# A change to a kernel

A Trainium2 kernel in Tile. Each change is traced through the code before it is run; then its result is given, and at the end why.

## The inputs

From the reference program:

~~~python
kernel_name = 'mk_conv_seq_d4_conv_nchw128_8b2629'
~~~

The reference program's inputs, by name, type and shape:

~~~text
x: float32 [4, 128, 64, 64]
L0_conv_Wq: float32 [128, 128]
L0_conv_bq: float32 [128]
L0_conv_Wk: float32 [128, 128]
L0_conv_bk: float32 [128]
L0_conv_Wv: float32 [128, 128]
L0_conv_bv: float32 [128]
L0_conv_gamma: float32 [1]
L1_conv_w_shift1: float32 [128, 128, 3, 3]
L1_conv_w_add1: float32 [128, 128, 3, 3]
L1_conv_bn1_gamma: float32 [128]
L1_conv_bn1_beta: float32 [128]
L1_conv_w_shift2: float32 [128, 128, 3, 3]
L1_conv_w_add2: float32 [128, 128, 3, 3]
L1_conv_bn2_gamma: float32 [128]
L1_conv_bn2_beta: float32 [128]
L2_conv_ln1_w: float32 [128]
L2_conv_ln2_w: float32 [128]
L2_conv_dw_w: float32 [64, 1, 3, 3]
L2_conv_dw_b: float32 [64]
L2_conv_qkvl_w: float32 [128, 64, 1, 1]
L2_conv_qkvl_b: float32 [128]
L2_conv_fc1_w: float32 [512, 128, 1, 1]
L2_conv_fc1_b: float32 [512]
L2_conv_pos_w: float32 [512, 1, 3, 3]
L2_conv_pos_b: float32 [512]
L2_conv_fc2_w: float32 [128, 512, 1, 1]
L2_conv_fc2_b: float32 [128]
L3_conv_illumination: float32 [2, 1, 32, 32]
L3_conv_gradient: float32 [2, 1, 32, 32]
L3_conv_illum_w: float32 [1, 129, 1, 1]
L3_conv_illum_b: float32 [1]
L3_conv_rms_w: float32 [128]
L3_conv_in_proj_w: float32 [512, 128]
L3_conv_conv_w: float32 [256, 1, 4]
L3_conv_conv_b: float32 [256]
L3_conv_x_proj_w: float32 [40, 256]
L3_conv_dt_proj_w: float32 [256, 8]
L3_conv_dt_proj_b: float32 [256]
L3_conv_A_log: float32 [256, 16]
L3_conv_A_b_log: float32 [256, 16]
L3_conv_D_param: float32 [256]
L3_conv_out_proj_w: float32 [128, 256]
L3_conv_ln_w: float32 [128]
L3_conv_ln_b: float32 [128]
L3_conv_alpha: float32 []
L3_conv_gamma: float32 []
~~~

## The kernel

This version passes the check below. Parts that the changes do not touch are left out, as marked.

~~~python
import math
from contextlib import ExitStack
from itertools import chain, islice
import concourse.bass as bass
import concourse.tile as tile
from concourse import mybir
from concourse._compat import with_exitstack
from concourse.masks import make_identity
F32 = mybir.dt.float32
BF16 = mybir.dt.bfloat16
U32 = mybir.dt.uint32
I32 = mybir.dt.int32
AF = mybir.ActivationFunctionType
ALU = mybir.AluOpType
AX = mybir.AxisListType
PSUM = bass.MemoryType.PSUM
DRAM = bass.MemoryType.DRAM
P = 128
B = 4
# ... lines 20 to 24 left out
NB = N // BK
RB = BK // W
TAPS = 9
# ... lines 28 to 32 left out
def rows(ap):
    return ap.rearrange("p (r w) -> p r w", w=W)
# ... lines 35 to 37 left out
    def __init__(self, nc, pool):
        self.pool = pool
        self.ident = pool.tile([P, P], F32, name="ident")
        make_identity(nc, self.ident)
        self.ones = pool.tile([P, P], F32, name="ones")
        nc.vector.memset(self.ones, 1.0)
        self.mean = pool.tile([P, P], F32, name="mean")
        nc.vector.memset(self.mean, 1.0 / P)
        self.eps = pool.tile([P, 1], F32, name="eps")
        nc.vector.memset(self.eps, 1e-5)
        self.one_col = pool.tile([P, 1], F32, name="one_col")
        nc.vector.memset(self.one_col, 1.0)
    def ln_and_exp(self, tc):
        tc.keep_in_program_order(tc.nc.scalar.preload_act_table_set("natural_log_exp_and_others"))
    def rstd(self, nc, out, var):
        nc.scalar.activation(out, var, AF.Ln, bias=self.eps)
        nc.scalar.activation(out, out, AF.Exp, scale=-0.5)
# ... lines 55 to 124 left out
        def largest(u):
            pt = ps_w.tile([P, 4, P], F32, tag="w", name=f"pt{u}")
            for t in range(4):
                nc.tensor.transpose(pt[:, t, :], unit[u, "mx"][:, bass.ts(t, P)], cm.ident)
            m4 = sb.tile([P, 4], F32, tag="m4", name=f"m4_{u}")
            nc.vector.tensor_reduce(m4, pt, AX.X, ALU.max)
            dg = sb.tile([P, 4, P], F32, tag="dg", bufs=1, name=f"dg{u}")
            for t in range(4):
                nc.vector.tensor_scalar(dg[:, t, :], cm.ident, m4[:, t : t + 1], None, ALU.mult)
            unit[u, "dg"] = dg
# ... lines 135 to 143 left out
                unit[u, "sum"] = sb.tile([P, BK], F32, tag="ssum", name=f"ssum{u}")
                nc.gpsimd.tensor_tensor(unit[u, "sum"], ets[u, 0], at, ALU.add)
            elif j > 1:
                nc.gpsimd.tensor_tensor(unit[u, "sum"], unit[u, "sum"], at, ALU.add)
# ... lines 148 to 155 left out
            nc.tensor.matmul(psm, cm.ones, unit[u, "sum"], start=True, stop=True)
# ... lines 157 to 169 left out
        for _ in keys_and_values(0):
# ... lines 171 to 173 left out
        units = B * NB
# ... lines 175 to 204 left out
    pw = sb.tile(flat, F32, tag="qp", name=f"{name}_pw")
# ... lines 206 to 215 left out
def quantized(tc, pool, w_shift, tag):
    nc = tc.nc
    powers = pool.tile([P, TAPS, P], BF16, name=f"{tag}wq")
    with tc.tile_pool(name=f"{tag}q", bufs=1) as qp:
        ws = qp.tile([P, TAPS * P], F32, name=f"{tag}ws")
        nc.sync.dma_start(ws, w_shift)
        wqs = qp.tile([P, TAPS * P], F32, name=f"{tag}wqf")
        quantize(nc, qp, ws, wqs, tag)
        nc.vector.tensor_copy(powers.rearrange("p t o -> p (t o)"), wqs)
    return powers
def thirds(tc, pool, x, name, bufs=2):
    nc, then = tc.nc, tc.keep_in_program_order
    parts = [pool.tile(x.shape, BF16, tag=f"third{i}", bufs=bufs, name=f"{name}_{i}") for i in range(3)]
    for i in range(2):
        then(nc.scalar.copy(parts[i], x))
        then(nc.vector.tensor_tensor(x if i == 0 else parts[2], x, parts[i], ALU.subtract))
    return parts
def shifted(tc, out, powers, parts, t):
    y, x = divmod(t, 3)
    for i, part in enumerate(parts):
        tc.keep_in_program_order(tc.nc.tensor.matmul(
            out, powers[:, t, :], part[:, y : y + RB, x : x + W],
            start=(t + i == 0), stop=(t == TAPS - 1 and i == 2),
        ))
# ... lines 240 to 242 left out
GROUPS = BK // P
TC = TAPS * P // 3
class Sparse:
    def __init__(self, tc, cm, ctx, w_add, tag, thirds=True):
        self.tc, self.cm, self.tag = tc, cm, tag
# ... lines 248 to 250 left out
        self.wa = cp.tile([P, TAPS * P], F32, name=f"{tag}wa")
# ... lines 252 to 263 left out
        nc.vector.tensor_reduce(self.high, self.wa, AX.X, ALU.max, negate=True)
        self.low = cp.tile([P, 1], F32, name=f"{tag}low")
        nc.vector.tensor_reduce(self.low, self.wa, AX.X, ALU.min, negate=True)
# ... lines 267 to 278 left out
        self.before = cp.tile([P, P], F32, name=f"{tag}before")
        nc.vector.tensor_scalar(self.before, self.place, self.lane, 1.0, ALU.subtract, ALU.is_gt)
        self.crowded = cp.tile([P, B * N // P], F32, name=f"{tag}crowded")
# ... lines 282 to 297 left out
        with tc.tile_pool(name=f"{tag}e", bufs=1) as ep, tc.tile_pool(name=f"{tag}ep", bufs=1, space=PSUM) as pp:
# ... lines 299 to 328 left out
        def pool(name, bufs, **kw):
            return ctx.enter_context(self.tc.tile_pool(name=f"{self.tag}{name}", bufs=bufs, **kw))
        self.tp = pool("t", 1)
        self.kp = pool("q", 2)
        self.rp, self.rings = pool("r", r_bufs), (r_bufs, r_bufs)
        self.lp = pool("l", 1)
# ... lines 335 to 337 left out
        self.ps_o = pool("po", 2, space=PSUM)
        self.ps_c = pool("pc", 1, space=PSUM)
# ... lines 340 to 343 left out
        nc, then, u = self.tc.nc, self.tc.keep_in_program_order, f"{self.tag}{q}"
        shape = [P, BK]
# ... lines 346 to 359 left out
        nc, then, u = self.tc.nc, self.tc.keep_in_program_order, f"{self.tag}{q}"
# ... lines 361 to 368 left out
        nc, then, u = self.tc.nc, self.tc.keep_in_program_order, f"{self.tag}{q}"
        small, data = [P, GROUPS], [P, GROUPS, TOP]
        def new(shape, name, dtype=F32):
# ... lines 372 to 378 left out
        count = new(small, "count")
        then(nc.vector.tensor_reduce(count, away.rearrange("p (j k) -> p j k", k=P), AX.X, ALU.add))
        then(nc.vector.tensor_scalar(count, count, 1.0 / FAR, float(P), ALU.mult, ALU.add))
        full = new(small, "full")
# ... lines 383 to 385 left out
        pb = self.ps_c.tile([P, 2, GROUPS], F32, tag="cv", name=f"pbase{u}")
        then(nc.tensor.matmul(pb[:, 0, :], self.before, full, start=True, stop=False, skip_group_check=True))
        then(nc.tensor.matmul(pb[:, 1, :], self.cm.ones, full, start=False, stop=True, skip_group_check=True))
        at, where = new(data, "at8"), new(data, "where", U32)
# ... lines 390 to 394 left out
        crowded = self.crowded[:, GROUPS * q : GROUPS * (q + 1)]
        then(nc.vector.tensor_scalar(crowded, pb[:, 1, :], float(P), None, ALU.is_gt))
        base = new(small, "base")
# ... lines 398 to 419 left out
        pl = self.ps_c.tile([P, GROUPS, FIELDS], F32, tag="cv", name=f"plist{u}")
# ... lines 421 to 427 left out
        for _ in range(AFTER):
            yield
        value, of = self.kp.tile(small, F32, tag="value", name=f"value{u}"), new([P, GROUPS, 2], "of")
# ... lines 431 to 447 left out
        nc, then, u = self.tc.nc, self.tc.keep_in_program_order, f"{self.tag}{q}"
        n, nw = len(ranks), BK // size
        hot = self.kp.tile([P, n, BK], F32, tag=f"hot{tag}", bufs=bufs, name=f"hot{tag}{u}")
        at = self.kp.tile([P, n, nw], F32, tag=f"at{tag}", bufs=bufs, name=f"at{tag}{u}")
        step = 2
        for l0 in range(0, n, step):
            m = min(step, n - l0)
            hp = self.kp.tile([P, step, BK], F32, tag="hp", bufs=1, name=f"hp{tag}{u}_{l0}")
# ... lines 456 to 467 left out
        nc, then, u = self.tc.nc, self.tc.keep_in_program_order, f"{self.tag}{q}"
        sp = self.tp.tile([P, BK], F32, tag="t0", name=f"sp{u}")
        then(nc.vector.scalar_tensor_tensor(sp, below, 1.0, v, ALU.subtract, ALU.mult))
        yield
        pt = self.ps_c.tile([P, GROUPS], F32, tag="cv", name=f"ptot{u}")
# ... lines 473 to 477 left out
        for _ in range(AFTER):
            yield
        total = self.kp.tile([P, GROUPS], F32, tag="total", name=f"total{u}")
        then(nc.vector.tensor_copy(total, pt))
        yield total
    def distance(self, on_act, at, name, weights=None):
        nc, then = self.tc.nc, self.raw
# ... lines 485 to 514 left out
        nc, then = self.tc.nc, self.tc.keep_in_program_order
        ts = self.op.tile([P, TAPS * P], F32, tag="ts", name=f"ts{self.tag}{name}")
# ... lines 517 to 544 left out
def sparse_adder(tc, cm, sp, x_d, wqs, stats, counts, p_d, y_d, tag):
    nc = tc.nc
    then = tc.keep_in_program_order
    with ExitStack() as ctx:
# ... lines 549 to 552 left out
        def fetch(q):
            if q >= blocks:
                return None
            b, k = divmod(q, NB)
            t = xin_pool.tile([P, RB + 2, HP], F32, tag="xin", name=f"{tag}xin{q}")
            then(nc.gpsimd.memset(t[:, :, 0:HP:HP - 1], 0.0))
            if k == 0:
                then(nc.gpsimd.memset(t[:, 0, 1 : 1 + W], 0.0))
            if k == NB - 1:
                then(nc.gpsimd.memset(t[:, RB + 1, 1 : 1 + W], 0.0))
            lo, hi = max(RB * k - 1, 0), min(RB * (k + 1) + 1, H)
            at = lo - (RB * k - 1)
            nc.sync.dma_start(t[:, at : at + hi - lo, 1 : 1 + W], rows(x_d[b])[:, lo:hi, :])
            return t
        near_ranks = [float(l + 1) for l in range(S_NEAR)]
        xins, parts, ready = {q: fetch(q) for q in range(2)}, {}, {}
# ... lines 569 to 572 left out
        def convolved(q):
            xins[q + 2] = fetch(q + 2)
            here = parts.pop(q)
            b, k = divmod(q, NB)
            pc = sp.ps_c.tile([P, BK], F32, tag="cv", name=f"{tag}pc{q}")
            for t in range(TAPS):
                shifted(tc, pc, wqs, here, t)
                yield
            split(q + 1)
            yield
            for _ in range(AFTER):
                yield
            v = pp.tile([P, BK], F32, tag="p", name=f"{tag}p{q}")
            then(nc.vector.tensor_scalar(v, pc, -1.0, None, ALU.mult))
            nc.sync.dma_start(p_d[b, :, bass.ts(k, BK)], v)
            yield v
# ... lines 589 to 613 left out
        for _ in found(0):
            pass
        groups = blocks * GROUPS
# ... lines 617 to 623 left out
        steps, due = iter(()), 0.0
        for m in range(groups):
# ... lines 626 to 631 left out
            def beside(of):
                nonlocal due
                for waits in list(ripe):
                    waits[0] -= 1
                    if waits[0] == 0:
                        finished(*waits[1:])
                        ripe.remove(waits)
                due += of * 88.0 / per
                while due >= 1.0:
                    due -= 1.0
                    next(steps, None)
# ... lines 643 to 645 left out
            for l in range(S_NEAR):
# ... lines 647 to 652 left out
                if l == 1 and waiting is not None:
# ... lines 654 to 657 left out
            waiting = (m, t, total[:, j : j + 1])
        combined(*waiting)
        for _, b, k in ripe:
            finished(b, k)
def sparse_rest(tc, cm, sp, left, stats, p_d, y_d, tag):
    nc = tc.nc
    F = 4
    with ExitStack() as ctx:
        bp = ctx.enter_context(tc.tile_pool(name=f"{tag}b", bufs=1))
        base = bp.tile([P, F], F32, name=f"{tag}base")
        for l in range(F):
            nc.vector.memset(base[:, l : l + 1], float(1 + l))
        with tc.For_i(0, left, F):
            with ExitStack() as inner_ctx:
# ... lines 672 to 674 left out
                for q in range(B * NB):
# ... lines 676 to 680 left out
                    of = sp.crowded[:, GROUPS * q : GROUPS * (q + 1)].unsqueeze(2).broadcast_to([P, GROUPS, P])
# ... lines 682 to 699 left out
SPAN = N + P
PLAN = (
# ... lines 702 to 705 left out
)
HELD = tuple(dense + len(packed) for dense, packed in PLAN)
MOST = max(HELD)
# ... lines 709 to 714 stand in the diff
    def __init__(self, rings):
        self.rings = rings
        self.start()
    def start(self):
        self.at = [0.0, 0.0]
        self.tensor = 0.0
        self.free = ([], [])
        self.made = []
# ... lines 723 to 738 left out
    def next(self):
        ends = []
        for e in range(2):
            ring, free = self.rings[e], self.free[e]
            nth = len(free) + sum(f == e for f in self.made) - ring
            late = free[nth] if nth >= 0 else 0.0
            ends.append(max(self.at[e], late) + self.MAKE[e])
        e = 1 if ends[1] < ends[0] else 0
        self.at[e] = ends[e]
        return e
# ... lines 749 to 753 left out
class Paced:
    def __init__(self, tc, pace):
        self.of, self.pace = tc, pace
    def __getattr__(self, name):
        return getattr(self.of, name)
# ... lines 759 to 764 stand in the diff
        self.pace = Pace(RINGS)
        self.tc = Paced(tc, self.pace)
        nc = tc.nc
        self.rows_d, self.taps_d, self.every_d = rows_d, taps_d, every_d
        cp = ctx.enter_context(tc.tile_pool(name=f"{tag}z", bufs=1))
        self.ones = cp.tile([P, P], BF16, name=f"{tag}ones")
# ... lines 771 to 781 left out
        self.minus = cp.tile([P, 1], F32, name=f"{tag}minus")
# ... lines 783 to 797 left out
        self.bad = cp.tile([P, B * MOST], F32, name=f"{tag}bad")
        nc.vector.memset(self.bad, 0.0)
        with tc.tile_pool(name=f"{tag}f", bufs=1) as fp:
# ... lines 801 to 809 left out
    def pools(self, ctx):
        def pool(name, bufs, **kw):
            return ctx.enter_context(self.tc.tile_pool(name=f"{self.tag}{name}", bufs=bufs, **kw))
        self.bp = pool("b", 4)
        self.qp = pool("q", 1)
        self.xp = pool("x", 2)
# ... lines 816 to 822 stand in the diff
        self.ps_t = pool("pt", 5, space=PSUM)
        self.ps_o = pool("po", 2, space=PSUM)
        self.ps_c = pool("pc", 1, space=PSUM)
# ... lines 826 to 833 stand in the diff
        groups = N // P
        def fetch(k):
            t = self.xp.tile([P, RB + 2, HP], F32, tag="xin", name=f"xin{u}_{k}")
            then(nc.gpsimd.memset(t[:, :, 0:HP:HP - 1], 0.0))
            if k == 0:
                then(nc.gpsimd.memset(t[:, 0, 1 : 1 + W], 0.0))
            if k == NB - 1:
                then(nc.gpsimd.memset(t[:, RB + 1, 1 : 1 + W], 0.0))
            lo, hi = max(RB * k - 1, 0), min(RB * (k + 1) + 1, H)
            at = lo - (RB * k - 1)
# ... lines 844 to 850 stand in the diff
        classes, state = [], {"rank": None}
        def flagged(i, pc):
            v = self.ap.tile([P, BK], F32, tag="v", name=f"v{u}_{i}")
            then(nc.scalar.activation(v, pc, AF.Identity, scale=-1.0))
            flags = []
            for name, at, op in (("some", 0.0, ALU.not_equal), ("within", self.low, ALU.is_lt), ("over", self.high, ALU.is_le)):
                f = self.ap.tile([P, BK], BF16, tag=name, name=f"{name}{u}_{i}")
                if flags:
                    then(nc.vector.scalar_tensor_tensor(f, v, at, flags[0], op, ALU.mult))
                else:
# ... lines 861 to 882 stand in the diff
                rank, self.line, cls, 0.0 if i == 0 else state["rank"][:, BK - 1 : BK], ALU.mult, ALU.add
            ))
            state["rank"] = rank
# ... lines 886 to 944 stand in the diff
        then(nc.vector.tensor_copy(base, pb[:, 0:1]))
        whole = self.lp.tile([P, 1], I32, tag="a_whole", name=f"whole{u}")
        then(nc.vector.tensor_copy(whole, base))
        then(nc.vector.tensor_scalar(whole, whole, 127, None, ALU.bitwise_and))
        low = self.lp.tile([P, 1], F32, tag="a_low", name=f"low{u}")
        then(nc.vector.tensor_copy(low, whole))
# ... lines 951 to 957 stand in the diff
            then(nc.tensor.matmul(
# ... lines 959 to 968 stand in the diff
        then(nc.vector.tensor_copy(self.number[s], to))
        then(nc.vector.tensor_scalar(self.inside_held[s], to, float(HELD[s] * P - 1), None, ALU.min))
        away = self.lp.tile([P, groups], F32, tag="a_away", name=f"away{u}")
        then(nc.vector.tensor_scalar(away, to, 0.5, 1e6, ALU.is_lt, ALU.mult))
        target = self.qp.tile([P, groups], I32, tag="target", name=f"target{u}")
        then(nc.vector.tensor_tensor(target, to, away, ALU.add))
        yield
        key = f"rows{u}"
        for g in range(groups):
            i, j = divmod(g, groups // 4)
            ins = nc.gpsimd.indirect_dma_start(
                self.rows_d[s], bass.IndirectOffsetOnAxis(ap=target[:, g : g + 1], axis=0), turned[i][:, j, :], None,
                bounds_check=SPAN - 1, oob_is_err=False,
            )
            self.tc.declare_no_dep(ins.ins, group=key, reason="rows of their own")
            self.tc.add_to_no_dep_group(key, ins.ins)
            if g % 4 == 3:
# ... lines 986 to 1029 stand in the diff
        then(nc.vector.tensor_scalar(below, v, self.low, None, ALU.is_ge))
        dead = new([P, P], "dead")
        then(nc.vector.scalar_tensor_tensor(dead, v, self.high, below, ALU.is_le, ALU.max))
# ... lines 1033 to 1035 left out
        sp = new([P, P], "sp")
        then(nc.vector.scalar_tensor_tensor(sp, below, 0.5, v, ALU.subtract, ALU.mult))
        yield
        count = new([P, WINS], "count")
        then(nc.vector.tensor_reduce(count, dead.rearrange("p (w j) -> p w j", j=32), AX.X, ALU.add))
        then(nc.vector.tensor_scalar(count, count, -1.0, float(32 - slots), ALU.mult, ALU.add))
        then(nc.vector.tensor_scalar(count, count, 0.0, None, ALU.max))
# ... lines 1043 to 1053 stand in the diff
        for r in range(rounds):
            where = self.lp.tile([P, WINS, 8], U32, tag="where", name=f"where{u}_{r}")
            for w in range(WINS):
# ... lines 1057 to 1060 left out
                    then(nc.vector.match_replace(part, at[:, r, w, :], part, -FAR))
                yield
            then(nc.vector.tensor_copy(of[:, r], where))
# ... lines 1064 to 1073 stand in the diff
                hot = self.hp.tile([P, 8, WINS, 32], F32, tag="hot", name=f"hot{u}_{r}")
                then(nc.vector.tensor_tensor(
                    hot[:, :m], self.spot.unsqueeze(1).unsqueeze(1).broadcast_to([P, m, WINS, 32]),
                    of[:, r, :, :m].rearrange("p w l -> p l w").unsqueeze(3).broadcast_to([P, m, WINS, 32]),
# ... lines 1078 to 1087 left out
        shape = [P, rounds, WINS, 8]
# ... lines 1089 to 1095 left out
        then(nc.vector.tensor_tensor(val, val, what[..., 0], ALU.subtract))
        yield
        then(nc.vector.tensor_copy(what[..., 1], val))
        then(nc.vector.tensor_tensor(what[..., 2], val, what[..., 1], ALU.subtract))
# ... lines 1100 to 1109 stand in the diff
            for l in range(kept):
                r, i = divmod(slots + l, 8)
                then(nc.tensor.matmul(
# ... lines 1113 to 1121 stand in the diff
        then(nc.vector.tensor_copy(meta, pl[:, :, 3:5]))
        self.taken = False
        lanes = self.kp.tile([P, WINS], I32, tag="lanes", name=f"lanes{u}")
# ... lines 1125 to 1132 left out
    def sized(self, at, name, weights=None):
# ... lines 1134 to 1137 left out
        nc, then = self.tc.nc, self.tc.keep_in_program_order
        ts = self.op.tile([P, TAPS * P], F32, tag="ts", name=f"ts{self.tag}{name}")
# ... lines 1140 to 1162 left out
    def dense_unit(self, u, got, beside, after):
        v, total = got
# ... lines 1165 to 1173 left out
    def packed_unit(self, u, slots, got, beside, after):
        total, below, at, hots, value, lanes, hot_l = got
# ... lines 1176 to 1196 left out
    def outputs(self, s, number, taps_d, stats, y_d):
        nc, then = self.tc.nc, self.tc.keep_in_program_order
        groups = N // P
        def fetch(g):
            t = self.bp.tile([P, TAPS * P], F32, tag="big", name=f"tr{self.tag}{s}_{g}")
            nc.gpsimd.indirect_dma_start(
                t, None, taps_d, bass.IndirectOffsetOnAxis(ap=number[:, g : g + 1], axis=0)
            )
            return t
        def finished(b, k):
            kind = 0 if k == 0 else 2 if k == NB - 1 else 1
            o = self.op.tile([P, BK], F32, tag="ev", name=f"ev{self.tag}{b}_{k}")
            then(nc.vector.scalar_tensor_tensor(
                o, self.bank(b, k), -1.0, self.edge[:, kind].rearrange("p r w -> p (r w)"), ALU.mult, ALU.subtract
            ))
            then(nc.vector.bn_stats(stats[:, NB * b + k, :], o))
            nc.sync.dma_start(y_d[b, :, bass.ts(k, BK)], o)
        ahead = [fetch(g) for g in range(3)]
        due = []
# ... lines 1216 to 1225 stand in the diff
            yield
def sorted_adder(tc, cm, st, load, wqs, stats, y_d):
    nc = tc.nc
    with ExitStack() as ctx:
        st.pools(ctx)
        waiting = []
        def closed():
            if waiting and next(waiting[0], 1):
                waiting.pop()
        def kept(t, u, total, of_set, at):
            def to(ts):
                nc.sync.dma_start(st.taps_d[of_set][at : at + P, :], ts)
            return st.written(t, u, total, to)
        def opened(s):
            yield from st.arranged(s, wqs, load)
            arranged.add(s)
        arranged = set()
# ... lines 1243 to 1255 stand in the diff
        def prepared(item):
            s, g = item
            def rows(t):
                nc.sync.dma_start(t, st.rows_d[s][P * g : P * g + P, :])
            u = f"{s}_{g}"
            many, packed = PLAN[s]
            if g < many:
                return st.dense(u, rows, ready[item])
            slots, rounds = packed[g - many]
            at = s * MOST + 1 + g - many
            return st.packed(u, rows, slots, rounds, st.bad[:, at : at + 1], ready[item])
# ... lines 1267 to 1315 stand in the diff
                t, total = st.dense_unit(u, got, beside, closed)
            else:
                t, total = st.packed_unit(u, packed[g - many][0], got, beside, closed)
                at_work.pop(0)
            waiting.append(kept(t, u, total, s, P * g))
        st.tied()
        while waiting:
            closed()
        for _ in st.outputs(B - 1, st.inside_held[B - 1], st.taps_d[B - 1], stats, y_d):
            pass
def sorted_rest(tc, cm, st, again, stats, y_d):
    nc = tc.nc
    trips = SPAN // P
    with ExitStack() as ctx:
        bp = ctx.enter_context(tc.tile_pool(name="a2y", bufs=1))
        lanes = bp.tile([P, 1], I32, name="lanes_all")
        nc.vector.tensor_copy(lanes, st.lane)
        with tc.For_i(0, again, 1):
            with ExitStack() as inner_ctx:
                st.pools(inner_ctx)
                for s in range(B):
                    got = []
                    def rows(t):
                        nc.gpsimd.indirect_dma_start(
                            t, None, st.rows_d[s], bass.IndirectOffsetOnAxis(ap=lanes, axis=0)
                        )
                    for _ in st.dense(f"rest{s}", rows, got):
                        pass
                    t, total = st.dense_unit(f"rest{s}", got, lambda: None, lambda: None)
# ... lines 1345 to 1358 left out
def largest(tc, cm, pool, of, name, scale):
    nc = tc.nc
    most = pool.tile([P, 1], F32, name=f"most{name}")
    nc.vector.tensor_reduce(most, of, AX.X, ALU.max)
    whole = pool.tile([1, 1], I32, name=f"whole{name}")
    with tc.tile_pool(name=f"pmost{name}", bufs=1, space=PSUM) as pp:
        pm = pp.tile([1, P], F32, name=f"pm{name}")
        nc.tensor.transpose(pm, most, cm.ident)
        top = pool.tile([1, 1], F32, name=f"top{name}")
        nc.vector.tensor_reduce(top, pm, AX.X, ALU.max)
        nc.vector.tensor_scalar(top, top, scale, None, ALU.mult)
        nc.vector.tensor_copy(whole, top)
    return whole
@with_exitstack
def layer1(ctx, tc, cm, w_shift1, w_add1, g1, b1, w_shift2, w_add2, g2, b2, x1d, p1d, y1d, y2d, rows_d, taps_d, every_d):
    nc = tc.nc
    lp = ctx.enter_context(tc.tile_pool(name="l1", bufs=1))
    def normalizer(mv, gamma, name):
        sc = cm.pool.tile([P, 1], F32, name=f"sc{name}")
# ... lines 1378 to 1386 left out
    with ExitStack() as sparse_ctx:
        qp = sparse_ctx.enter_context(tc.tile_pool(name="a1w", bufs=1))
        wq1 = quantized(tc, qp, w_shift1, "a1")
        sp = Sparse(tc, cm, sparse_ctx, w_add1, "a1")
        sparse_adder(tc, cm, sp, x1d, wq1, stats1, counts, p1d, y1d, "a1")
        left = largest(tc, cm, lp, counts, "1", 1.0)
        sparse_rest(tc, cm, sp, nc.values_load(left, min_val=0, max_val=P), stats1, p1d, y1d, "a1r")
    mv1 = cm.pool.tile([P, 2], F32, name="mv1")
    nc.vector.bn_aggr(mv1, stats1.rearrange("p s v -> p (s v)"))
    mean1, sc1 = normalizer(mv1, vec["g1"], "1")
    def normed(b, lo, hi, t):
        nc.sync.dma_start(t, rows(y1d[b])[:, lo:hi, :])
        def landed():
            tc.keep_in_program_order(nc.vector.tensor_scalar(t, t, mean1, sc1, ALU.subtract, ALU.mult))
            tc.keep_in_program_order(nc.scalar.activation(t, t, AF.Relu, bias=vec["b1"]))
        return landed
    stats2 = lp.tile([P, B * NB, 6], F32, name="stats2")
    with ExitStack() as sorted_ctx:
        qp = sorted_ctx.enter_context(tc.tile_pool(name="a2w", bufs=1))
        wq2 = quantized(tc, qp, w_shift2, "a2")
        st = Sorted(tc, cm, sorted_ctx, w_add2, rows_d, taps_d, every_d, "a2")
        sorted_adder(tc, cm, st, normed, wq2, stats2, y2d)
        again = largest(tc, cm, lp, st.bad, "2", float(SPAN // P))
        sorted_rest(tc, cm, st, nc.values_load(again, min_val=0, max_val=SPAN // P), stats2, y2d)
    mv2 = cm.pool.tile([P, 2], F32, name="mv2")
# ... lines 1412 to 1415 left out
    due = 0.0
    for _ in main:
# ... lines 1418 to 1421 left out
def layer2(tc, cm, xp, bn2, x1d, y2d, ln1, ln2, dw_w, dw_b, qkvl_w, qkvl_b, fc1_w, fc1_b, pos_w, pos_b, fc2_w, fc2_b):
# ... lines 1423 to 1425 left out
    then = tc.keep_in_program_order
    with ExitStack() as ctx:
        cp = ctx.enter_context(tc.tile_pool(name="l2c", bufs=1))
        big = ctx.enter_context(tc.tile_pool(name="l2b", bufs=1))
        sb = ctx.enter_context(tc.tile_pool(name="l2s", bufs=2))
        ps = ctx.enter_context(tc.tile_pool(name="l2p", bufs=3, space=PSUM))
        ps_a = ctx.enter_context(tc.tile_pool(name="l2a", bufs=1, space=PSUM))
        ps_f = ctx.enter_context(tc.tile_pool(name="l2f", bufs=1, space=PSUM))
        def load(shape, src, name, p0=0):
# ... lines 1435 to 1480 left out
        mean, sc, b2 = bn2
        def residual(b, own=False):
# ... lines 1483 to 2277 left out
def kernel_body(ctx: ExitStack, tc: tile.TileContext, i: dict, out: bass.AP):
# ... lines 2279 to 2303 left out
    with tc.tile_pool(name="xp", bufs=1) as xpool:
# ... lines 2305 to 2384 left out
def kernel(**inputs):
# ... lines 2386 to 2390 left out
    for name, a in laid_out(_np, {k: _np.asarray(v) for k, v in inputs.items()}).items():
        a = _np.ascontiguousarray(a)
        arrays[f"in_{name}"] = a
        args[name] = nc.dram_tensor(f"in_{name}", a.shape, mybir.dt.from_np(a.dtype), kind="ExternalInput").ap()
    out = nc.dram_tensor("out_0", (B, P, N), F32, kind="ExternalOutput").ap()
    with tile.TileContext(nc) as tc:
        kernel_body(tc, args, out)
    r = _run(nc, [arrays], core_ids=[0])
    return r.results[0]["out_0"].reshape(B, P, H, W)
def unit2(tc, cm, lp, a, y2d, so, rows_d, taps_d, every_d):
    nc = tc.nc
    mv1 = cm.pool.tile([P, 2], F32, name="mv1")
    nc.sync.dma_start(mv1, a["mv"])
    b1 = cm.pool.tile([P, 1], F32, name="b1")
    nc.sync.dma_start(b1, a["b1"])
    sc = cm.pool.tile([P, 1], F32, name="sc")
    cm.rstd(nc, sc, mv1[:, 1:2])
    mean1, sc1 = mv1[:, 0:1], sc
    def normed(b, lo, hi, t):
        nc.sync.dma_start(t, rows(a["x"][b])[:, lo:hi, :])
        def landed():
            tc.keep_in_program_order(nc.vector.tensor_scalar(t, t, mean1, sc1, ALU.subtract, ALU.mult))
            tc.keep_in_program_order(nc.scalar.activation(t, t, AF.Relu, bias=b1))
        return landed
    stats2 = lp.tile([P, B * NB, 6], F32, name="stats2")
    with ExitStack() as sorted_ctx:
        qp = sorted_ctx.enter_context(tc.tile_pool(name="a2w", bufs=1))
        wq2 = quantized(tc, qp, a["ws"], "a2")
        st = Sorted(tc, cm, sorted_ctx, a["wa"], rows_d, taps_d, every_d, "a2")
        sorted_adder(tc, cm, st, normed, wq2, stats2, y2d)
        again = largest(tc, cm, lp, st.bad, "2", float(SPAN // P))
        nc.sync.dma_start(a["flag"], again)
        sorted_rest(tc, cm, st, nc.values_load(again, min_val=0, max_val=SPAN // P), stats2, y2d)
    mv2 = cm.pool.tile([P, 2], F32, name="mv2")
    nc.vector.bn_aggr(mv2, stats2.rearrange("p s v -> p (s v)"))
    nc.sync.dma_start(so, mv2)
~~~

## The check

Each version is built for the chip and then run in the instruction-level simulator with its race detector on. The run must end, and the outputs must be finite and agree with the reference within bounds. A version can fail by a data race, a semaphore race, a deadlock, NaN or inf, wrong values, a read of memory that it has not written, or a refusal by the build. The simulator fills memory that was never written with NaN and refuses most reads of bytes that still belong to an earlier tile. Tile gives a tile its slot at its first write; tiles of one tag take their slots in the order in which the code first writes them, while other ready work may be reordered; a deadlock over slots is found when the kernel is built. The race detector takes semaphore waits and drains, with what follows from them, as order. Queue order serves between TensorE's matmuls and transposes, except in the row-tile case below; on another engine it does not order a compute instruction's write after an earlier compute instruction's read, whatever the distance. It also counts as data races, when nothing orders them, two engines on one PSUM bank and 32-partition quadrant, reads included; two matmuls from different row tiles of one tiling mode into one bank and quadrant; and two Pool instructions in which different Q7 cores both read or both write the same 16 partitions, the cores being counted from each operand's start partition. A wait on an engine's compute instruction covers its earlier compute instructions. Most reads of SBUF or PSUM bytes last written under another tensor's name are refused, padding included.

## Change 1, to the kernel above

~~~diff
--- before.py
+++ after.py
@@ -709,6 +709,8 @@
 WINS = P // 32
 LATE = 5
 RINGS = (6, 4)
+TENSOR = "tensor"
+BURST, HOLD, SWITCH = 24, 12, 0.8
 class Pace:
     MAKE = (0.78, 1.2)
     USE = 0.53
@@ -759,6 +761,22 @@
     def keep_in_program_order(self, inst):
         self.pace.charge(inst)
         return self.of.keep_in_program_order(inst)
+class Stream:
+    def __init__(self, work, item=None):
+        self.work, self.item = work, item
+        self.tensor, self.until, self.over = False, 0, False
+    def go(self, at):
+        was = self.tensor
+        token = next(self.work, StopIteration)
+        self.over = token is StopIteration
+        self.tensor = token is TENSOR
+        if was and not self.tensor:
+            self.until = at + HOLD
+    def step(self, at):
+        if self.over or self.tensor or at < self.until:
+            return False
+        self.go(at)
+        return True
 class Sorted(Sparse):
     def __init__(self, tc, cm, ctx, w_add, rows_d, taps_d, every_d, tag):
         super().__init__(tc, cm, ctx, w_add, tag, thirds=False)
@@ -816,7 +834,7 @@
         self.ap = pool("a", 2)
         self.kp = pool("k", 2)
         self.lp = pool("l", 1)
-        self.hp = pool("h", 6)
+        self.hp = pool("h", 7)
         self.rp, self.rings = pool("r", 4), RINGS
         self.gp = pool("g", 4)
         self.op = pool("o", 2)
@@ -826,8 +844,9 @@
         self.banks, self.begun = {}, set()
         self.taken = False
     def bank_c(self):
+        yield TENSOR
         while self.taken:
-            yield
+            yield TENSOR
         self.taken = True
     def arranged(self, s, wqs, load):
         nc, then, u = self.tc.nc, self.tc.keep_in_program_order, f"{self.tag}{s}"
@@ -844,7 +863,16 @@
             landed = load(s, lo, hi, t[:, at : at + hi - lo, 1 : 1 + W])
             def third():
                 landed()
-                return thirds(self.tc, self.xp, t, f"x3{u}_{k}", 1)
+                yield
+                parts = [
+                    self.xp.tile(t.shape, BF16, tag=f"third{i}", bufs=1, name=f"x3{u}_{k}_{i}") for i in range(3)
+                ]
+                for i in range(2):
+                    then(nc.scalar.copy(parts[i], t))
+                    yield
+                    then(nc.vector.tensor_tensor(t if i == 0 else parts[2], t, parts[i], ALU.subtract))
+                    yield
+                return parts
             return third
         order = self.qp.tile([P, groups], F32, tag="order", name=f"order{u}")
         turned = [self.bp.tile([P, groups // 4, P], F32, tag="big", name=f"turned{u}_{i}") for i in range(4)]
@@ -861,22 +889,19 @@
                     then(nc.vector.tensor_scalar(f, v, at, None, op))
                 flags.append(f)
             return v, flags
-        def counted(i, v, flags):
+        def key_of(i, flags):
             key = self.ps_o.tile([P, BK], F32, tag="out", name=f"key{u}_{i}")
             for j, (by, f) in enumerate(zip((self.ones, self.weight, self.unweight), flags)):
                 then(nc.tensor.matmul(key, by, f, start=(j == 0), stop=(j == 2)))
-            yield
-            for _ in range(LATE):
-                yield
+            return key
+        def classed(i, key):
             whole = self.ap.tile([P, BK], I32, tag="whole", bufs=1, name=f"whole{u}_{i}")
             then(nc.scalar.activation(whole, key, AF.Identity, bias=self.under))
             yield
-            turn = self.ps_o.tile([P, GROUPS, P], F32, tag="out", name=f"turn{u}_{i}")
-            for j in range(GROUPS):
-                then(nc.tensor.transpose(turn[:, j, :], v[:, bass.ts(j, P)], self.cm.ident))
             then(nc.vector.tensor_scalar(whole, whole, 8, None, ALU.logical_shift_right))
             cls = self.qp.tile([P, BK], BF16, tag=f"cls{i}", name=f"cls{u}_{i}")
             then(nc.vector.tensor_scalar(cls, whole, float(P), self.level, ALU.min, ALU.is_equal))
+            classes.append(cls)
             yield
             rank = self.ap.tile([P, BK], F32, tag="rank", name=f"rank{u}_{i}")
             then(nc.vector.tensor_tensor_scan(
@@ -886,59 +911,69 @@
             yield
             own = self.ap.tile([P, BK], F32, tag="own", bufs=1, name=f"own{u}_{i}")
             then(nc.vector.tensor_tensor(own, rank, cls, ALU.mult))
-            classes.append(cls)
-            for _ in range(LATE - 2):
-                yield
-            each = groups // 4 // GROUPS
-            then(nc.scalar.copy(turned[i // each][:, GROUPS * (i % each) : GROUPS * (i % each + 1), :], turn))
-            yield own
-        def placed(i, own):
+            return own
+        def turn_of(i, v):
+            turn = self.ps_o.tile([P, GROUPS, P], F32, tag="out", name=f"turn{u}_{i}")
+            for j in range(GROUPS):
+                then(nc.tensor.transpose(turn[:, j, :], v[:, bass.ts(j, P)], self.cm.ident))
+            return turn
+        def place_of(i, own):
             pr = self.ps_o.tile([P, GROUPS], F32, tag="out", name=f"pr{u}_{i}")
             for j in range(GROUPS):
                 then(nc.tensor.matmul(
                     pr[:, j : j + 1], own[:, bass.ts(j, P)], self.cm.one_col, start=(j == 0),
                     stop=(j == GROUPS - 1), skip_group_check=True,
                 ))
-            for _ in range(LATE):
-                yield
-            then(nc.vector.tensor_copy(order[:, GROUPS * i : GROUPS * (i + 1)], pr))
-            yield
-        ahead = [fetch(0)()]
-        last = None
+            return pr
+        each = groups // 4 // GROUPS
+        coming = fetch(0)
+        here = yield from coming()
+        v = flags = pc = None
         for i in range(NB + 1):
-            own = None
+            if i + 1 < NB:
+                coming = fetch(i + 1)
             if i < NB:
-                here = ahead.pop(0)
-                if i + 1 < NB:
-                    coming = fetch(i + 1)
                 pc = self.ps_o.tile([P, BK], F32, tag="out", name=f"pc{u}_{i}")
-            count = counted(i - 1, *last) if last else iter(())
-            for t in range(TAPS):
+            def convolved(y):
                 if i < NB:
-                    shifted(self.tc, pc, wqs, here, t)
-                    yield
-                if t >= 3:
-                    for _ in range(2):
-                        own = next(count, None) or own
-                        yield
-            for o in count:
-                own = o or own
+                    for t in range(3 * y, 3 * y + 3):
+                        shifted(self.tc, pc, wqs, here, t)
+            yield TENSOR
+            if i:
+                key = key_of(i - 1, flags)
+            convolved(0)
+            yield
+            if i:
+                own = yield from classed(i - 1, key)
+                yield TENSOR
+                turn = turn_of(i - 1, v)
+                convolved(1)
+                yield
+                then(nc.scalar.copy(turned[(i - 1) // each][:, GROUPS * ((i - 1) % each) : GROUPS * ((i - 1) % each + 1), :], turn))
+                yield TENSOR
+                pr = place_of(i - 1, own)
+                convolved(2)
+                yield
+                then(nc.vector.tensor_copy(order[:, GROUPS * (i - 1) : GROUPS * i], pr))
+            else:
+                yield TENSOR
+                convolved(1)
+                yield
+                yield TENSOR
+                convolved(2)
+                yield
+            if i < NB:
+                v, flags = flagged(i, pc)
                 yield
             if i + 1 < NB:
-                ahead.append(coming())
-            if i < NB:
-                last = i, *flagged(i, pc)
-                last = last[1:]
-            yield
-            if own is not None:
-                yield from placed(i - 1, own)
+                here = yield from coming()
         rank = state["rank"]
+        yield TENSOR
         pb = self.ps_o.tile([P, 2], F32, tag="out", name=f"pb{u}")
         total = rank[:, BK - 1 : BK]
         then(nc.tensor.matmul(pb[:, 0:1], self.before, total, start=True, stop=False, skip_group_check=True))
         then(nc.tensor.matmul(pb[:, 1:2], self.cm.ones, total, start=False, stop=True, skip_group_check=True))
-        for _ in range(LATE):
-            yield
+        yield
         bad = self.bad[:, s * MOST : s * MOST + 1]
         then(nc.vector.tensor_scalar(bad, pb[:, 1:2], float(HELD[s] * P - 1), None, ALU.is_gt))
         base = self.lp.tile([P, 1], F32, tag="a_base", name=f"base{u}")
@@ -951,7 +986,7 @@
         two = self.lp.tile([P, 2], BF16, tag="a_two", name=f"two{u}")
         then(nc.vector.tensor_tensor(two[:, 0:1], base, low, ALU.subtract))
         then(nc.vector.tensor_copy(two[:, 1:2], low))
-        yield
+        yield TENSOR
         pd = self.ps_o.tile([P, groups, 2], F32, tag="out", name=f"pd{u}")
         for g in range(groups):
             i, j = divmod(g, GROUPS)
@@ -959,10 +994,7 @@
                 pd[:, g, :], classes[i][:, bass.ts(j, P)], two, start=(g == 0), stop=(g == groups - 1),
                 skip_group_check=True,
             ))
-            if j == GROUPS - 1:
-                yield
-        for _ in range(LATE):
-            yield
+        yield
         to = self.lp.tile([P, groups], F32, tag="a_to", name=f"to{u}")
         then(nc.vector.tensor_reduce(to, pd, AX.X, ALU.add))
         then(nc.vector.tensor_tensor(to, to, order, ALU.add))
@@ -986,44 +1018,31 @@
                 yield
     def loaded(self, u, rows):
         nc, then = self.tc.nc, self.tc.keep_in_program_order
-        t = self.ap.tile([P, P], F32, tag="lr", name=f"lr{u}")
+        t = self.ap.tile([P, P], F32, tag="lr", bufs=3, name=f"lr{u}")
         rows(t)
-        yield
-        yield
+        for _ in range(LATE):
+            yield
         yield from self.bank_c()
         pv = self.ps_c.tile([P, P], F32, tag="cv", name=f"pv{u}")
         then(nc.tensor.transpose(pv, t, self.cm.ident))
-        for _ in range(LATE):
-            yield
+        yield
         v = self.kp.tile([P, P], F32, tag="vc", bufs=4, name=f"vc{u}")
         then(nc.scalar.copy(v, pv))
         self.taken = False
-        yield v
-    def summed(self, u, of, by, scale):
+        return t, v
+    def dense(self, u, rows, got):
         nc, then = self.tc.nc, self.tc.keep_in_program_order
-        yield from self.bank_c()
-        pt = self.ps_c.tile([P, 1], F32, tag="cv", name=f"pt{u}")
-        then(nc.tensor.matmul(pt, of, by, start=True, stop=True))
-        for _ in range(LATE):
-            yield
+        t, v = yield from self.loaded(u, rows)
         total = self.kp.tile([P, 1], F32, tag="total", bufs=6, name=f"total{u}")
-        then(nc.vector.tensor_scalar(total, pt, scale, None, ALU.mult))
-        self.taken = False
-        yield total
-    def dense(self, u, rows, got):
-        for v in self.loaded(u, rows):
-            if v is None:
-                yield
-        for total in self.summed(u, v, self.minus, 1.0):
-            if total is None:
-                yield
+        then(nc.vector.tensor_reduce(total, t, AX.X, ALU.add))
+        then(nc.vector.tensor_scalar(total, total, -1.0, None, ALU.mult))
         got.extend((v, total))
+        yield
     def packed(self, u, rows, slots, rounds, bad, got):
         nc, then = self.tc.nc, self.tc.keep_in_program_order
         kept = 8 * rounds - slots
-        for v in self.loaded(u, rows):
-            if v is None:
-                yield
+        _, v = yield from self.loaded(u, rows)
+        yield
         def new(shape, name, dtype=F32):
             return self.lp.tile(shape, dtype, tag=name, name=f"{name}{u}")
         below = self.kp.tile([P, P], F32, tag="below", name=f"below{u}")
@@ -1043,11 +1062,16 @@
         full = new([P, WINS], "full")
         then(nc.vector.tensor_scalar(full, count, float(kept), 1000.0, ALU.is_gt, ALU.mult))
         then(nc.vector.tensor_tensor(full, full, count, ALU.add))
-        yield
         yield from self.bank_c()
-        pb = self.ps_c.tile([P, 2, WINS], F32, tag="cv", name=f"pbase{u}")
-        then(nc.tensor.matmul(pb[:, 0, :], self.before, full, start=True, stop=False, skip_group_check=True))
-        then(nc.tensor.matmul(pb[:, 1, :], self.cm.ones, full, start=False, stop=True, skip_group_check=True))
+        pb = self.ps_c.tile([P, 2 * WINS + 1], F32, tag="cv", name=f"pbase{u}")
+        then(nc.tensor.matmul(pb[:, 0:WINS], self.before, full, start=True, stop=False, skip_group_check=True))
+        then(nc.tensor.matmul(
+            pb[:, WINS : 2 * WINS], self.cm.ones, full, start=False, stop=False, skip_group_check=True
+        ))
+        then(nc.tensor.matmul(
+            pb[:, 2 * WINS : 2 * WINS + 1], sp, self.cm.one_col, start=False, stop=True, skip_group_check=True
+        ))
+        yield
         at = self.kp.tile([P, rounds, WINS, 8], F32, tag="at", name=f"at{u}")
         of = new([P, rounds, WINS, 8], "of")
         hots = []
@@ -1064,10 +1088,12 @@
             yield
             if r == 0:
                 crowded = new([P, WINS], "crowded")
-                then(nc.vector.tensor_scalar(crowded, pb[:, 1, :], float(P), None, ALU.is_gt))
+                then(nc.vector.tensor_scalar(crowded, pb[:, WINS : 2 * WINS], float(P), None, ALU.is_gt))
                 then(nc.vector.tensor_reduce(bad, crowded, AX.X, ALU.max))
                 base = new([P, WINS], "base")
-                then(nc.vector.scalar_tensor_tensor(base, crowded, 1000.0, pb[:, 0, :], ALU.mult, ALU.add))
+                then(nc.vector.scalar_tensor_tensor(base, crowded, 1000.0, pb[:, 0:WINS], ALU.mult, ALU.add))
+                total = self.kp.tile([P, 1], F32, tag="total", bufs=6, name=f"total{u}")
+                then(nc.vector.tensor_scalar(total, pb[:, 2 * WINS : 2 * WINS + 1], 2.0, None, ALU.mult))
                 self.taken = False
             if 8 * r < slots:
                 m = min(8, slots - 8 * r)
@@ -1100,10 +1126,6 @@
         yield
         then(nc.vector.scalar_tensor_tensor(what[..., 3], of, 1.0, valid, ALU.add, ALU.mult))
         then(nc.vector.tensor_scalar(what[..., 4], valid, self.lane, None, ALU.mult))
-        yield
-        for total in self.summed(u, sp, self.cm.one_col, 2.0):
-            if total is None:
-                yield
         yield from self.bank_c()
         pl = self.ps_c.tile([P, WINS, FIELDS], F32, tag="cv", name=f"plist{u}")
         for w in range(WINS):
@@ -1113,9 +1135,7 @@
                     pl[:, w, :], seats[:, w, kept - l : kept - l + P], what[:, r, w, i, :],
                     start=(w + l == 0), stop=(w == WINS - 1 and l == kept - 1), skip_group_check=True,
                 ))
-            yield
-        for _ in range(LATE):
-            yield
+        yield
         value = self.kp.tile([P, WINS], F32, tag="value", name=f"value{u}")
         then(nc.vector.tensor_reduce(value, pl[:, :, 0:3], AX.X, ALU.add))
         meta = new([P, WINS, 2], "meta")
@@ -1216,10 +1236,13 @@
         for g in range(groups):
             b, n = s, g
             ts = ahead.pop(0)
+            if g == 0:
+                for _ in range(2 * BURST):
+                    yield
+            yield TENSOR
             self.combine(b, n, ts)
             if g + 3 < groups:
                 ahead.append(fetch(g + 3))
-            yield
             yield
             for k in self.done(n):
                 finished(b, k)
@@ -1243,13 +1266,10 @@
         for _ in opened(0):
             pass
         items = []
-        units = {}
         for s, (many, packed) in enumerate(PLAN):
-            start = len(items)
             for i in range(len(packed)):
                 lo, hi = many * i // len(packed), many * (i + 1) // len(packed)
                 items += [(s, g) for g in (*range(lo, hi), many + (i * 7) % len(packed))]
-            units[s] = 4 * sum(32 if g < many else packed[g - many][0] + 1 for _, g in items[start:])
         def is_dense(item):
             return item[1] < PLAN[item[0]][0]
         ready = {item: [] for item in items}
@@ -1267,49 +1287,52 @@
         packs = [item for item in items if not is_dense(item)]
         solid = [item for item in items if is_dense(item)]
         at_work, nexts = [], []
-        side = iter(())
-        due = {"side": 0.0, "pack": 0.0, "next": 0.0}
+        side = Stream(iter(()))
+        made = 0
         def begin():
             if packs and len(at_work) < 2 and packs[0][0] in arranged:
-                at_work.append((packs[0], prepared(packs.pop(0))))
+                at_work.append(Stream(prepared(packs[0]), packs.pop(0)))
             if solid and not nexts and solid[0][0] in arranged:
-                nexts.append((solid[0], prepared(solid.pop(0))))
-        def step(of):
-            for item, work in of:
-                if not ready[item]:
-                    next(work, None)
-                    return
+                nexts.append(Stream(prepared(solid[0]), solid.pop(0)))
+        def due():
+            return [stream for stream in at_work if not ready[stream.item]][:1] + nexts
+        def burst():
+            before = st.pace.tensor
+            for stream in (*due(), side):
+                if stream.tensor:
+                    stream.go(made)
+            if st.pace.tensor > before:
+                st.pace.tensor += SWITCH
+        def beside():
+            nonlocal made
+            made += 1
+            if made % BURST == 0:
+                burst()
+                return
+            begin()
+            side.step(made)
+            for stream in reversed(due()):
+                if stream.step(made):
+                    break
         for at, item in enumerate(items):
             s, g = item
             many, packed = PLAN[s]
             if at == 0 or items[at - 1][0] != s:
-                for _ in side:
+                for _ in side.work:
                     pass
-                streams, steps = [], 0
+                streams = []
                 if s + 1 < B:
                     streams.append(opened(s + 1))
-                    steps += 8 * (25 + 3 * LATE) + 30
                 if s > 0:
                     streams.append(st.outputs(s - 1, st.inside_held[s - 1], st.taps_d[s - 1], stats, y_d))
-                    steps += 32 * 3
-                side = chain(*streams)
+                side = Stream(chain(*streams))
             begin()
             while not ready[item]:
-                step(at_work)
-                step(nexts)
+                for stream in due():
+                    stream.go(made)
             if is_dense(item):
                 nexts.clear()
                 begin()
-            def beside():
-                for kind, rate in (("side", 1.05 * steps / units[s]), ("pack", 48.0 * len(packed) / units[s]), ("next", 0.25)):
-                    due[kind] += rate
-                    while due[kind] >= 1.0:
-                        due[kind] -= 1.0
-                        if kind == "side":
-                            next(side, None)
-                        else:
-                            begin()
-                            step(at_work if kind == "pack" else nexts)
             u = f"{s}_{g}"
             got = ready[item]
             if is_dense(item):
~~~

### Trace

1. The hunks, in order.
- Constants `TENSOR`, `BURST, HOLD, SWITCH = 24, 12, 0.8`, and a new class `Stream`.
- `hp` goes from 6 to 7 slots; `bank_c` now yields `TENSOR`.
- `third()` becomes a generator with the body of `thirds` inlined (tags `third0..2`, one slot each).
- `counted` and `placed` are split into `key_of`, `classed`, `turn_of` and `place_of`; the block loop is rewritten (PSUM tag `out`, 2 slots).
- The `pb` and `pd` waits in `arranged` become one yield each.
- `lr` gets 3 slots; `loaded` returns `(t, v)`; `summed` is removed.
- The dense total comes from `tensor_reduce` on `t`; the packed total is a third matmul into `pb`, now `[P, 9]`.
- `outputs` pauses 48 yields at g == 0, after its gathers.
- `sorted_adder` replaces rate-based stepping by `Stream.step` and `burst`.

2. Slots of tag `out` (2). At i = 1 the first writes are key0, pc1 (`convolved(0)`), turn0, pr0. pc0 was read by `flagged(0)` before key0, so one slot holds key0 and the other takes pc1. key0 is read by the `whole` activation before turn0's first write; turn0 is copied before pr0; pr0 is copied before key1. pc1 is read by `flagged(1)` before pc2. A middle trip repeats this. At i = NB no pc is made and `convolved` does nothing. pb and pd follow in sequence. No slot cycle arises.

3. Could `convolved` read the wrong `here`? The closure reads it at the call. `here = yield from coming()` comes after `convolved(2)`, so the third slots are overwritten only after block i's 27 matmuls are issued. In the inlined thirds, copy 0, `t = t - p0`, copy 1, `p2 = t - p1` match the old arithmetic. At i = NB-1 no fetch is made and `coming` is not run again.

4. The pc accumulation is interrupted by turn and pr, and key stands before its first matmul. Each lives in another tile, hence another bank; start flags clear only their own bank. The pc flags stay `t + i == 0` and t = 8, i = 2, so the sums survive.

5. `classes.append(cls)` now comes earlier, still once per block in order 0..NB-1. `state["rank"]` is read by the next scan with two slots. `v` of block i-1 is read by `turn_of` before `flagged(i)` writes. These reads all have writers.

6. Packed pb: columns 0:4 with start=True clear the bank's bits; columns 4:8 and 8:9 with start=False find clear bits and overwrite, which is the PSUM page's rule for groups on disjoint columns. lhsT `sp` [128,128], rhs `one_col` [128,1], out [128,1], all F32. `sp` is written before `count`. The total is read times 2.0 before `self.taken = False`, as scale 2.0 was before.

7. Dense total: the old one was sum_k v[k,m]*minus[k] with v = t transposed; the new one is -sum_k t[m,k]. They agree if `minus` holds -1. Its memset is not printed, but the packed form 2*(below-0.5)*v gives -v where below = 0, which fits -1. The reduce runs along the free axis of an SBUF tile, which VectorE supports.

8. Can `taken` lock the streams? `while not ready[item]` drives every stream in `due()`, and a holder releases after its copy. Both unready streams are in `due()`. A ready packed stream has released at `meta`. A dense stream is cleared only when ready. `next(work, StopIteration)` on an exhausted stream is harmless. Closed.

9. Space: `hot` is 8*4*32*4 = 4096 B, so one more slot adds 4096 B, and `lr` adds 512 B. The total cannot be formed from the printed lines.

10. `side` and the order of DRAM traffic. `kept(...)` is a generator whose `to(ts)` issues `nc.sync.dma_start(st.taps_d[of_set][at : at + P, :], ts)`. It advances only through `closed()`, one `next` a call; `waiting.pop()` comes only at exhaustion. It is appended after its unit ends. So when s switches from 2 to 3, the last unit of set 2 sits in `waiting`, its store not yet issued.

11. Is that store issued before `outputs(2)` gathers `taps_d[2]`? For s = 1 and 2, `chain` runs `opened(s + 1)` first, with many yields, so `closed` runs many times meanwhile. For s = 3 = B-1 no `opened` is appended, and `streams` is just `outputs(2)`. The new `side = Stream(...)` has `tensor` False and `until` 0, so the first non-burst `beside()` calls `side.step(made)`, which enters `outputs`. That immediately runs `ahead = [fetch(g) for g in range(3)]`, three gathers of `taps_d[2]`. The 2 * BURST yields stand after it and do not delay it.

12. Old timing: rate 1.05*96/units[3], where units is 4*(32 per dense unit, slots+1 per packed). With some 25 units it is near 0.04, so the first side step came some 25 or more `beside` calls later, leaving time for `closed`. The new code leaves at most a call or two. The bodies of `dense_unit` and `written`, which place `after` and the yields, are left out. `next(waiting[0], 1)` shows that `written` has at least one yield, and `to` takes the whole ts. The store therefore probably needs several `closed` calls. The end of `sorted_adder` closes everything with `while waiting: closed()` before `outputs(B - 1, ...)`, which shows the need.

13. Effect: the gather is traced before the store, so Tile orders the store after the gather, and no race remains. The last unit's 128 rows of `taps_d[2]` are unwritten when read. Gathers 0 to 2 fetch 384 scattered positions, and some of those very likely point into that unit. The bytes are NaN unless the unseen setup fills `taps_d`. If nothing stops the run before that, `combine` multiplies them into the banks, and NaN reaches `bn_stats` and y_d.

14. Weighing: PSUM slots, bits and arithmetic hold. The early gather at s = 3 is the one fault met, fixed by program order rather than by schedule, but conditional on where unseen `dense_unit` calls `after`. The forecast is NaN from taps rows gathered before their store, with a pass still possible if `written` stores before the first `beside`.

Verdict before the run: it produces NaN or inf (chance of passing: 40 in 100).

### Result

The version produced NaN or inf.

~~~text
NonfiniteError: taps_d2_66 has 9216 nan elements, 6.25% of the runs that the gather moves
~~~

## Trying a fix

Steps 11 to 13: `taps_d2_66` fits a gather of `taps_d[2]`. Its 9216 NaN elements are 8 rows of `TAPS * P` = 1152, and 8 of 128 rows is 6.25%. The repair tried here holds `outputs` until the generators in `waiting` at the set's change are exhausted.

~~~diff
--- before.py
+++ after.py
@@ -1260,4 +1260,7 @@
                 nc.sync.dma_start(st.taps_d[of_set][at : at + P, :], ts)
             return st.written(t, u, total, to)
+        def settled(stores):
+            while any(store in stores for store in waiting):
+                yield
         def opened(s):
             yield from st.arranged(s, wqs, load)
@@ -1325,4 +1328,5 @@
                     streams.append(opened(s + 1))
                 if s > 0:
+                    streams.append(settled(list(waiting)))
                     streams.append(st.outputs(s - 1, st.inside_held[s - 1], st.taps_d[s - 1], stats, y_d))
                 side = Stream(chain(*streams))
@@ -1345,4 +1349,6 @@
         while waiting:
             closed()
+        for _ in side.work:
+            pass
         for _ in st.outputs(B - 1, st.inside_held[B - 1], st.taps_d[B - 1], stats, y_d):
             pass
~~~

`settled` yields until `closed` has popped the previous set's last generator, so its store precedes every gather in program order. The wait makes `side` end later, and the last set had no drain; the added loop finishes `outputs(2)` and does nothing if it is already exhausted. The wait would never end only if a generator stayed in `waiting` for a whole set. The remaining risk is a hidden fault, such as bank reuse. Chance of passing: 83 in 100.

The patched version passed the check.

The run confirms that gathers held behind the earlier stores are enough for this check; it was not run on a chip. The patch cures the fault with a condition, not a count of yields, and covers every set. It delays the start of set 2's gathers until the last store of set 2 has been issued. `for _ in side.work:` was not tested alone: `side` may already have been exhausted there. How soon `closed` empties `waiting` rests on left-out bodies.

## Why change 1 failed

Tile takes dependencies in program order, so a store issued after the gather that needs it can only be ordered behind that gather. The rule comes from the language and the code, not from timing. Before the change, two things covered these lines: `opened(s + 1)` ahead of `outputs` in the chain, and at the last set the slow `side` rate, a matter of how many `beside` calls came first and not a condition. A chip would gather whatever those DRAM rows held: real harm, not run.

The trace in hindsight. The forecast was right, by the right cause: steps 10 to 13, above all step 11. False: step 8, "Both unready streams are in `due()`": `[:1]` admits one packed stream, and a second unready one is left out; it has not been started, so it holds nothing. Step 10, "`kept(...)` is a generator": it is a plain function that returns what `st.written` returns. Step 12 says `next(waiting[0], 1)` "shows" at least one yield; that call works with none. The first result settles that the store came too late. Step 12 also draws "some 25 or more `beside` calls" from the rate, which does not follow: the old `due` was set once before the loop over the units, so `due["side"]` carried a remainder into the last set and the first step could come sooner. The "25 units" and the 0.04 rate rested on the left-out lines of PLAN; "at most a call or two" follows from the printed `beside()` and `Stream`, while how many `closed()` calls the store needs rests on left-out bodies, a count that the patched version does not depend on. The message stops at the gather, so NaN in y_d was not seen.

To carry over. When a generator's steps are rescheduled, find what can now run earlier, first of all what stands before its first yield: a gather, there or later, needs every store it reads to be already issued in program order. Check this at the last set, where the work usually chained ahead of it is missing.
